# Token layer with combined weights and language-biased top-two low-rank experts

A Trainium2 kernel in raw Bass, and a series of changes to it. Each change is traced through the code, then its result is given.

The kernel first builds a combined weight matrix in four blocks of `c_plain`, using seven block products over 7 * HALF chunk steps, each operand split into a high and a low float32r part. DMA queues load the chunks, ScalarE rounds most of the high parts, VectorE forms the block sums and the low parts, and TensorE accumulates three products per split pair in PSUM. It then walks the tokens two tiles at a time, adding a language bias to the gate logits, choosing two experts per token and mixing in low-rank terms. All buffers are placed by hand, several of them reused, and hand-overs between engines are counted semaphores with explicit waits. GpSimd prepares the identity, the masks and the expert numbers.

## The inputs

The reference program's inputs, by name, type and shape:

~~~text
x: float32 [32, 64, 1024]
itok_B_0_7: int32 [32]
L0_cond_W: float32 [1024, 1024]
L0_cond_Wr: float32 [8, 1024]
L0_cond_A: float32 [8, 16, 1024]
L0_cond_B: float32 [8, 1024, 16]
L0_ffn_W: float32 [1024, 1024]
L0_ffn_b: float32 [1024]
L0_ffn_A: float32 [4, 8, 1024]
L0_ffn_Bm: float32 [4, 1024, 8]
L0_ffn_Wr: float32 [4, 1024]
~~~

## The kernel

This version passes the check below. Parts that the changes do not touch are left out, as marked.

~~~python
import concourse.bass as bass
from concourse import mybir
from contextlib import ExitStack
def adaln_ffn_kernel(nc, part_2, part_1, part_3, part_4, tokens, gate_proj, mix_rows, language, out):
    F32 = mybir.dt.float32
    F32R = mybir.dt.float32r
    I32 = mybir.dt.int32
    U32 = mybir.dt.uint32
    ALU = mybir.AluOpType
    ACT = mybir.ActivationFunctionType
    AX = mybir.AxisListType
    P = 128
    BANK = 512
    D = out.shape[1]
    KC = D // P
    HALF = KC // 2
    TILES = out.shape[0] // P
    PAIRS = TILES // 2
    E1 = 8
    ER1 = gate_proj.shape[2] - E1
    R1 = ER1 // E1
    E2 = 4
    MIX = mix_rows.shape[0]
# ... lines 24 to 26 left out
    LANG_BIAS = 5.0
    HB = part_4.shape[2]
    HZ = D // 2
    HSEC = HB - HZ
    ROWS_A = HALF * P
    MCOLS = 2 * HB
    WIDE = 354
    HTAIL = HB - WIDE
    ZT = HZ - WIDE
    GH = (ER1 + E1) // 2
    NARROW = GH + HTAIL
    GATE_AT = WIDE - GH
    SEC_AT = GH + ZT
    STORED = 3 * P
    CUT = (0, 2 * P, HB)
    WARM_UP = 7
    STEPS_F = 7 * HALF
    RING = 6
    Q_P2, Q_P1, Q_P5, Q_P3, Q_P6, Q_P7, Q_P4 = range(7)
    C21, C11, C12, C22 = range(4)
    B11, B22, B21 = range(3)
    T1, T2, T3, T4 = range(4)
    S2, S1, S3, S4 = range(4)
    S_MADE = {S2: 2, S1: 2, S3: 3, S4: 4}
    S_NO_FIRST = {S2: 1, S1: 2, S3: 3, S4: 4}
    S_NO = {S2: 1, S3: 2, S1: 3, S4: 4}
    BANK_A, BANK_B, BANK_C, BANK_D, BANK_T, BANK_U, BANK_WARM = 3, 0, 1, 2, 4, 7, 7
    BANK_NA, BANK_NB, BANK_NC = 6, 7, 4
    FIRST_BANK = (0, 0, 1, 1)
    SECOND_BANK = (2, 3, 6, 7)
    RT_BANK = 4
    ctx = ExitStack()
    with ctx:
        def sb(name, shape, dt=F32):
            return ctx.enter_context(nc.sbuf_tensor(name, shape, dt))
        def sem(name):
            return ctx.enter_context(nc.semaphore(name))
# ... lines 64 to 68 left out
        with nc.sbuf_tensor("c_plain", [P, 4, HALF, HB], F32) as c_plain:
# ... lines 70 to 95 left out
        with nc.sbuf_tensor("bt_high", [P, KC, P], F32R) as bt_high, \
                nc.sbuf_tensor("bt_low", [P, KC, P], F32R) as bt_low:
            pass
        stage = sb("stage", [P, 2, D])
        IN_W = ROWS_A + P + HB
        with nc.sbuf_tensor("in_1", [P, HALF, IN_W], F32) as in_1, \
                nc.sbuf_tensor("in_2", [P, HALF, IN_W], F32) as in_2, \
                nc.sbuf_tensor("in_3", [P, HALF, 2 * ROWS_A + HB], F32) as in_3, \
                nc.sbuf_tensor("in_4", [P, HALF, HB], F32) as in_4, \
                nc.sbuf_tensor("a_sum", [P, HALF, ROWS_A], F32) as a_sum, \
                nc.sbuf_tensor("a_high", [P, RING, ROWS_A], F32R) as a_high, \
                nc.sbuf_tensor("a_low", [P, RING, ROWS_A], F32R) as a_low, \
                nc.sbuf_tensor("b_high", [P, RING, HB], F32R) as b_high, \
                nc.sbuf_tensor("b_low", [P, RING, HB], F32R) as b_low:
# ... lines 110 to 114 left out
        def block_pair(n, name, highs, lows):
            highs[n] = sb(name + "_high", [P, HALF, WIDE], F32R)
            lows[n] = sb(name + "_low", [P, HALF, WIDE], F32R)
# ... lines 118 to 135 left out
        sums = ctx.enter_context(nc.psum_tensor("sums", [P, 8, BANK], F32))
# ... lines 137 to 149 left out
        A_OF = {Q_P2: a12, Q_P1: a11, Q_P5: s1, Q_P3: s4, Q_P6: s2, Q_P7: s3, Q_P4: a22}
        B_OF = {Q_P2: b21, Q_P1: b11, Q_P5: t1, Q_P3: b22, Q_P6: t2, Q_P7: t3, Q_P4: t4}
        LOW_RANK = {Q_P2: HALF, Q_P1: 0, Q_P5: 0, Q_P3: HALF}
        low_rank_in = {Q_P2: in_2[:, :, ROWS_A + HB:IN_W], Q_P1: in_1[:, :, ROWS_A + HB:IN_W]}
        gate_in = c_plain[:, C12, :, :].rearrange("p k c -> p (k c)")[:, 0:KC * (ER1 + E1)]
        mix_in = c_plain[0:MIX, C12, :, :].rearrange("p k c -> p (k c)")[:, KC * (ER1 + E1):KC * (ER1 + E1) + D]
        c0_sum = c_plain[:, C22, 0, :]
        tn_high = {T1: t_narrow[:, C22, :, 0:NARROW], T2: ct_high[:, 0:HALF, 1, :],
                   T3: t_narrow[:, C11, :, 0:NARROW], T4: t_narrow[:, C12, :, NARROW:2 * NARROW]}
        tn_low = {T1: t_narrow[:, C21, :, 0:NARROW], T2: ct_low[:, 0:HALF, 1, :],
                  T3: t_narrow[:, C12, :, 0:NARROW], T4: t_narrow[:, C22, :, NARROW:2 * NARROW]}
        cn_high = {B11: ct_high[:, 0:HALF, 0, :], B21: ct_high[:, HALF:KC, 0, :], B22: ct_high[:, HALF:KC, 1, :]}
        cn_low = {B11: ct_low[:, 0:HALF, 0, :], B21: ct_low[:, HALF:KC, 0, :], B22: ct_low[:, HALF:KC, 1, :]}
        TN_ORDER = (T1, T3, T2, T4)
        here_1 = [sem(f"here_1_{k}") for k in range(HALF)]
        here_2 = [sem(f"here_2_{k}") for k in range(HALF)]
        here_3 = [sem(f"here_3_{k}") for k in range(HALF)]
        here_4 = [sem(f"here_4_{k}") for k in range(HALF)]
        here_2_first = [sem(f"here_2_first_{i}") for i in range(3)]
        gate_here = sem("gate_here")
        mix_here = sem("mix_here")
        lang_here = sem("lang_here")
        ident_made = sem("ident_made")
        mask_made = sem("mask_made")
        expert_made = sem("expert_made")
        first_high = sem("first_high")
        first_b_high = sem("first_b_high")
        first_low = sem("first_low")
        second_a_high = sem("second_a_high")
        second_b_high = sem("second_b_high")
        second_b_low = sem("second_b_low")
        op_a_high = sem("op_a_high")
        op_b_high = sem("op_b_high")
        op_split = sem("op_split")
        f_s1 = sem("f_s1")
        f_s2 = sem("f_s2")
        f_s3 = sem("f_s3")
        f_s4 = sem("f_s4")
        f_t1 = sem("f_t1")
        f_t2 = sem("f_t2")
        f_t3 = sem("f_t3")
        f_t4 = sem("f_t4")
# ... lines 192 to 277 left out
        c_done = sem("c_done")
        d_done = sem("d_done")
        tails_out = sem("tails_out")
        a_out = sem("a_out")
        b_out = sem("b_out")
        c_out = sem("c_out")
        d_out = sem("d_out")
        stored = [sem("stored_0"), sem("stored_1")]
        stored_a = sem("stored_a")
        tails_copied = sem("tails_copied")
        ones_made = sem("ones_made")
        s_first = stage[:, :, :].rearrange("p t (h k c) -> p (t h) k c", h=2, c=P)
        def as_f32(t):
            return t.bitcast(F32)
        def bank(n, a=0, b=WIDE):
            return sums[:, n, a:b]
        def narrow_bank(n):
            return sums[:, n, 0:NARROW]
        def tails(a, b):
            return sums[:, BANK_T:BANK_T + 2, 0:2 * NARROW].rearrange("p t (h c) -> p t h c", h=2)[:, :, :, a:b]
        def tail_of_tile(t, a, b):
            return sums[:, BANK_T + t, 0:2 * NARROW].rearrange("p (h c) -> p h c", h=2)[:, :, a:b]
        def z_of(t, a, b):
            return t.rearrange("p (h c) -> p h c", h=2)[:, :, a:b]
        rows_tail = rows[:, :, :].rearrange("p t (h c) -> p t h c", h=2)[:, :, :, WIDE:HZ]
        def wide_at(h):
            return slice(h * HZ, h * HZ + WIDE)
        def row_tile(dt):
            at = (dt + 2) % HALF * P
            return slice(at, at + P)
        def of_step(n):
            return n // HALF, n % HALF
        def row_sums(dt, p, a=0, b=None):
            b = CUT[p + 1] - CUT[p] if b is None else b
            if p == 0:
                return sums[:, FIRST_BANK[dt], dt % 2 * CUT[1] + a:dt % 2 * CUT[1] + b]
            return sums[:, SECOND_BANK[dt], a:b]
        def rt_sums(p, a=0, b=None):
            b = CUT[p + 1] - CUT[p] if b is None else b
            return sums[:, RT_BANK + p, a:b]
        def two_tiles(lower, p):
            if p == 0:
                return sums[:, FIRST_BANK[2 * lower], :].rearrange("p (t c) -> p t c", t=2)
            n = SECOND_BANK[2 * lower]
            return sums[:, n:n + 2, 0:HB - CUT[1]]
        def two_rows(c, lower, p):
            return c_plain[:, c, 2 * lower:2 * lower + 2, CUT[p]:CUT[p + 1]]
        def wide_of(c):
            return c_plain[:, c, :, 0:WIDE]
        def tail_of(c):
            return c_plain[:, c, :, WIDE:HB]
        def tail_part(t, c):
            h = HALF if c in (C21, C22) else 0
            return t[:, h:h + HALF, 1 if c in (C12, C22) else 0, GH:NARROW]
        def narrow_of(c):
            return c_plain[:, c, :, GATE_AT:HB]
        def ut_plain_at(partitions, c, n):
            h, c = divmod(c, P // 2)
            return narrow[partitions, :, h, c:c + n]
        def ut_plain_half(h):
            return narrow[:, :, h, 0:P // 2]
        def half_of(t, h):
            return t[:, :, h * P // 2:(h + 1) * P // 2]
        def stored_at(h):
            return slice(h * HZ, h * HZ + STORED)
        def sync_program(sp):
# ... lines 344 to 349 left out
            for k in range(HALF):
                sp.dma_start(in_3[:, k, :], part_3[k]).then_inc(here_3[k], 16)
            for k in range(HALF):
                sp.dma_start(in_4[:, k, :], part_4[k]).then_inc(here_4[k], 16)
            sp.dma_start(gate_in, gate_proj.rearrange("p k c -> p (k c)")).then_inc(gate_here, 16)
            sp.dma_start(mix_in, mix_rows).then_inc(mix_here, 16)
            sp.dma_start(lang_i[:, :], language).then_inc(lang_here, 16)
            for odd in range(2):
                sp.dma_start(rows[:, odd, :], tokens[odd]).then_inc(x_here[odd], 16)
            def load_pair(j):
                sp.wait_ge(s_made, 4 * j)
                for odd in range(2):
                    sp.wait_ge(x_split[odd], j)
                    sp.dma_start(stage[:, odd, :], tokens[2 * j + odd]).then_inc(x_here[odd], 16)
            def store(j):
                sp.wait_ge(tails_out, j + 1)
                sp.wait_ge(a_out, j + 1)
                sp.wait_ge(c_out, j + 1)
                sp.dma_start(out[bass.ds(2 * j * P, P), :], rows[:, 0, :]).then_inc(stored[0], 16)
                sp.wait_ge(b_out, j + 1)
                sp.wait_ge(d_out, j + 1)
                sp.dma_start(out[bass.ds((2 * j + 1) * P, P), :], rows[:, 1, :]).then_inc(stored[1], 16)
            def store_last(j):
                def block_out(t, h):
                    at = stored_at(h)
                    return sp.dma_start(out[(2 * j + t) * P:(2 * j + t + 1) * P, at], rows[:, t, at])
                def tail_out(t):
                    return sp.dma_start(z_of(out[(2 * j + t) * P:(2 * j + t + 1) * P, :], STORED, HZ),
                                        z_of(rows[:, t, :], STORED, HZ))
                sp.wait_ge(tails_out, j + 1)
                tail_out(0).then_inc(stored[0], 16)
                tail_out(1).then_inc(stored[1], 16)
# ... lines 382 to 400 left out
            store_last(PAIRS - 1)
        def gpsimd_program(pool):
            nc.gpsimd.memset(ident[:, :], 0.0).then_inc(ident_made, 1)
            pool.wait_ge(ident_made, 1)
            nc.gpsimd.affine_select(out=ident[:, :], in_=ident[:, :], compare_op=ALU.not_equal, fill=1.0,
                                    base=0, pattern=[[-1, P]], channel_multiplier=1).then_inc(ident_made, 1)
            nc.gpsimd.iota(expert_no[:, :], pattern=[[1, E1]], base=0, channel_multiplier=0,
                           allow_small_or_imprecise_dtypes=True).then_inc(expert_made, 1)
            nc.gpsimd.memset(mix_is_low[:, :], 0.0).then_inc(mask_made, 1)
            pool.wait_ge(mask_made, 1)
            nc.gpsimd.memset(mix_is_low[2 * ER2:3 * ER2, :], 1.0).then_inc(mask_made, 1)
            pool.wait_ge(mask_made, 2)
            nc.gpsimd.affine_select(out=mix_is_low[:, :], in_=mix_is_low[:, :], compare_op=ALU.not_equal, fill=1.0,
                                    base=-(MIX - 1), pattern=[[0, 1]], channel_multiplier=1).then_inc(mask_made, 1)
            pool.wait_ge(mask_made, 3)
            nc.gpsimd.tensor_scalar(mix_sign[:, :], mix_is_low[:, :], -2.0, 1.0, ALU.mult, ALU.add)\
                .then_inc(mask_made, 1)
        def scalar_program(act):
            act.dma_start(in_2[:, 0, ROWS_A:ROWS_A + CUT[1]], part_2[0, :, ROWS_A:ROWS_A + CUT[1]])\
                .then_inc(here_2_first[1], 16)
            act.dma_start(in_2[:, 0, ROWS_A + CUT[1]:IN_W], part_2[0, :, ROWS_A + CUT[1]:IN_W])\
                .then_inc(here_2_first[2], 16)
            def copy(out_, in_):
                return nc.scalar.activation(out_, in_, ACT.Copy)
            act.wait_ge(here_2_first[0], 16)
            copy(a_high[:, 0, 2 * P:ROWS_A], a12[:, 0, 2 * P:ROWS_A]).then_inc(first_high, 1)
            act.wait_ge(here_2[0], 16)
            copy(a_high[:, 0, 0:2 * P], a12[:, 0, 0:2 * P]).then_inc(first_high, 1)
            act.wait_ge(here_2_first[2], 16)
            copy(b_high[:, 0, CUT[1]:HB], b21[:, 0, CUT[1]:HB]).then_inc(first_high, 1)
            copy(bt_high[:, HALF, :], low_rank_in[Q_P2][:, 0, :]).then_inc(first_high, 1)
            def round_step(n):
# ... lines 433 to 439 left out
                elif q == Q_P5:
                    act.wait_ge(f_s1, k + 1)
                    act.wait_ge(f_t1, k + 1)
                elif q == Q_P3:
                    act.wait_ge(f_s4, k + 1)
                    act.wait_ge(here_4[k], 16)
                elif q == Q_P6:
                    act.wait_ge(f_s2, k + 1)
                    act.wait_ge(f_t2, k + 1)
                elif q == Q_P7:
                    act.wait_ge(f_s3, k + 1)
# ... lines 451 to 461 left out
            def copy_out(q, c):
                for lower in range(2):
                    act.wait_ge(lower_done if lower else upper_done, q + 1)
                    for p in range(2):
                        copy(two_rows(c, lower, p), two_tiles(lower, p)).then_inc(copied_out, 1)
            def round_x(j, odd, x=stage):
                act.wait_ge(x_here[odd], 16 * j + 16)
                copy(st_high[:, odd, :, :].rearrange("p k c -> p (k c)"), x[:, odd, :]).then_inc(x_rounded[odd], 1)
            def round_s(j, n, plain=s_plain):
                act.wait_ge(s_made, 4 * j + S_MADE[n])
                copy(s_high[:, n, :, :], plain[:, n, :, :]).then_inc(s_rounded, 1)
            def round_tail(c):
                copy(tail_part(ct_high, c), tail_of(c)).then_inc(ct_rounded, 1)
            def round_block(n, c):
                copy(cw_high[n][:, :, :], wide_of(c)).then_inc(cw_rounded, 1)
            def round_t(n, c):
                copy(t_high[n][:, :, :], wide_of(c)).then_inc(t_rounded, 1)
# ... lines 479 to 492 left out
            act.wait_ge(gate_here, 16)
            copy(ct_high[:, :, :, 0:GH], gate_in.rearrange("p (k h c) -> p k h c", k=KC, h=2)).then_inc(gate_high, 1)
            round_step(14)
            act.wait_ge(mix_here, 16)
# ... lines 497 to 508 left out
            copy(c0_high[:, 1, 0:CUT[1]], rt_sums(0))
            copy(c0_high[:, 1, CUT[1]:HB], rt_sums(1)).then_inc(c0_rounded, 1)
            act.wait_ge(op_split, Q_P7 * HALF)
            round_step(20)
# ... lines 513 to 542 left out
            def round_tn(n, made):
                act.wait_ge(made, 1)
                copy(tn_high[n], narrow_of(C12 if n == T3 else C11)).then_inc(tn_rounded, 1)
            def round_next(j, n, done):
                act.wait_ge(done, j)
                round_s(j, n)
            def pair(j, first=False, second=False, last=False):
# ... lines 550 to 557 left out
                if steady:
                    act.wait_ge(tails_out, j)
                    act.wait_ge(p1n_done, j - 1)
                    copy(narrow[:, 1, 0, :], narrow_bank(BANK_NA)).then_inc(r1n_read, 1)
# ... lines 562 to 599 left out
                act.wait_ge(v_turned, j + 1)
                copy(vt[2 * ER2:3 * ER2, :, :], vt_plain[0:ER2, :, :])
                copy(vt[0:ER2, :, :], vt_plain[0:ER2, :, :]).then_inc(v_rounded, 1)
                if not first and not last:
                    round_next(j + 1, S3, p7_done)
                if not steady:
                    if not first:
                        act.wait_ge(stored[0], 16 * j)
                    act.wait_ge(tails_done, j + 1)
                    copy(rows_tail, tails(GH, SEC_AT)).then_inc(tails_copied, 1)
                if not last:
                    act.wait_ge(p4_done, j + 1)
                    round_x(j + 1, 1)
                if not first:
                    act.wait_ge(stored[0], 16 * j)
                act.wait_ge(a_done, j + 1)
                copy(rows[:, 0, wide_at(0)], bank(BANK_A)).then_inc(a_out, 1)
                if first:
                    round_next(j + 1, S2, p6_done)
# ... lines 619 to 626 left out
            act.wait_ge(a_out, PAIRS)
            act.wait_ge(tails_out, PAIRS)
            act.dma_start(out[(TILES - 2) * P:(TILES - 1) * P, stored_at(0)], rows[:, 0, stored_at(0)])\
                .then_inc(stored_a, 16)
        def vector_program(dve):
            dve.wait_ge(ident_made, 2)
            nc.vector.tensor_scalar(vt[3 * ER2:MIX, :, :], ident[3 * ER2:MIX, :].unsqueeze(1).to_broadcast([2, 2, P]),
                                    0.0, 1.0, ALU.mult, ALU.add).then_inc(ones_made, 1)
            def low_part(dst, src, high):
                return nc.vector.tensor_tensor(dst, src, as_f32(high), ALU.subtract)
            def minus(dst, a, b):
                return nc.vector.tensor_tensor(dst, a, b, ALU.subtract)
            dve.wait_ge(here_2_first[1], 16)
# ... lines 640 to 647 left out
            dve.wait_ge(first_high, 3)
            low_part(b_low[:, 0, CUT[1]:HB], b21[:, 0, CUT[1]:HB], b_high[:, 0, CUT[1]:HB]).then_inc(first_low, 1)
            dve.wait_ge(first_high, 4)
            low_part(bt_low[:, HALF, :], low_rank_in[Q_P2][:, 0, :], bt_high[:, HALF, :]).then_inc(op_split, 1)
            def split_step(n):
                q, k = of_step(n)
                dve.wait_ge(op_a_high, n)
                low_part(a_low[:, n % RING, :], A_OF[q][:, k, :], a_high[:, n % RING, :])
                if q in (Q_P2, Q_P1):
                    c = LOW_RANK[q] + k
                    low_part(bt_low[:, c, :], low_rank_in[q][:, k, :], bt_high[:, c, :])
                dve.wait_ge(op_b_high, n - 1)
                low_part(b_low[:, n % RING, :], B_OF[q][:, k, :], b_high[:, n % RING, :]).then_inc(op_split, 1)
            def add_identity(c):
                diagonal = c_plain[:, c, :, :].rearrange("p k c -> p (k c)")
                first = diagonal[:, 0:(HALF - 1) * (HB + P)].rearrange("p (k c) -> p k c", c=HB + P)[:, :, 0:P]
                last = diagonal[:, (HALF - 1) * (HB + P):(HALF - 1) * (HB + P) + P]
                nc.vector.tensor_tensor(first, first, ident[:, :].unsqueeze(1).to_broadcast([P, HALF - 1, P]), ALU.add)
                return nc.vector.tensor_tensor(last, last, ident[:, :], ALU.add)
            def make_s1_t1(k):
                dve.wait_ge(here_3[k], 16)
                nc.vector.tensor_tensor(s1[:, k, :], a21[:, k, :], a22[:, k, :], ALU.add).then_inc(f_s1, 1)
                minus(t1[:, k, :], b12[:, k, :], b11[:, k, :]).then_inc(f_t1, 1)
            def make_s2(k):
                dve.wait_ge(f_s1, k + 1)
                minus(s2[:, k, :], s1[:, k, :], a11[:, k, :]).then_inc(f_s2, 1)
            def make_s4(k, n=1):
                dve.wait_ge(f_s2, k + n)
                minus(s4[:, k:k + n, :], a12[:, k:k + n, :], s2[:, k:k + n, :]).then_inc(f_s4, n)
            def make_t2(k, n=1):
                for i in range(k, k + n):
                    dve.wait_ge(here_4[i], 16)
                dve.wait_ge(f_t1, k + n)
                minus(t2[:, k:k + n, :], b22[:, k:k + n, :], t1[:, k:k + n, :]).then_inc(f_t2, n)
            def make_s3():
                dve.wait_ge(f_s1, HALF)
                minus(s3, a11, a21).then_inc(f_s3, HALF)
            def make_t3():
                dve.wait_ge(f_t1, HALF)
                minus(t3, b22, b12).then_inc(f_t3, HALF)
            def make_t4():
                dve.wait_ge(f_t2, HALF)
                minus(t4, b21, t2).then_inc(f_t4, HALF)
            def add_out(q, c, lower, onto):
                if lower:
                    dve.wait_ge(stepped, (q + 1) * HALF)
                else:
                    dve.wait_ge(upper_done, q + 1)
                for p in range(2):
                    nc.vector.tensor_tensor(two_rows(c, lower, p), two_tiles(lower, p), two_rows(onto, lower, p),
                                            ALU.add).then_inc(added_out, 1)
            def split_x(j, odd, x=stage):
                dve.wait_ge(x_rounded[odd], j + 1)
                low_part(st_low[:, odd, :, :].rearrange("p k c -> p (k c)"), x[:, odd, :],
                         st_high[:, odd, :, :].rearrange("p k c -> p (k c)")).then_inc(x_split[odd], 1)
            def split_s(j, n, plain=s_plain, no=S_NO):
                dve.wait_ge(s_rounded, 4 * j + no[n])
                low_part(s_low[:, n, :, :], plain[:, n, :, :], s_high[:, n, :, :]).then_inc(s_split, 1)
            TAIL_ORDER = (C11, C12, C22, C21)
            def add_s(j, n, plain, x=stage):
                def block_of(odd, h):
                    return x[:, odd, h * HALF * P:(h + 1) * HALF * P]
                def s_of(n):
                    return plain[:, n, :, :].rearrange("p k c -> p (k c)")
                if n == S1:
# ... lines 713 to 715 left out
                    dve.wait_ge(x_here[1], 16 * j + 16)
                    nc.vector.tensor_tensor(s_of(S1), block_of(1, 0), block_of(1, 1), ALU.add).then_inc(s1_made, 1)
                elif n == S2:
                    dve.wait_ge(s1_made, j + 1)
                    minus(s_of(S2), s_of(S1), block_of(0, 0)).then_inc(s_made, 2)
                elif n == S3:
                    minus(s_of(S3), block_of(0, 0), block_of(1, 0)).then_inc(s_made, 1)
                else:
                    dve.wait_ge(s_made, 4 * j + 2)
                    minus(s_of(S4), block_of(0, 1), s_of(S2)).then_inc(s_made, 1)
            MADE = (S1, S2, S3, S4)
            def split_tail(c):
                dve.wait_ge(ct_rounded, TAIL_ORDER.index(c) + 1)
                low_part(tail_part(ct_low, c), tail_of(c), tail_part(ct_high, c)).then_inc(ct_split, 1)
            def split_block(n, c):
                dve.wait_ge(cw_rounded, n + 1)
                low_part(cw_low[n][:, :, :], wide_of(c), cw_high[n][:, :, :]).then_inc(cw_split, 1)
            def split_t(n, c):
                dve.wait_ge(t_rounded, n + 1)
                low_part(t_low[n][:, :, :], wide_of(c), t_high[n][:, :, :]).then_inc(t_split, 1)
            def make_t(dst, a, b, made):
                minus(wide_of(dst), wide_of(a), wide_of(b)).then_inc(made, 1)
            dve.wait_ge(here_2[1], 16)
            nc.vector.tensor_copy(b_high[:, 1, :], b21[:, 1, :]).then_inc(second_b_high, 1)
            dve.wait_ge(second_b_high, 1)
            low_part(b_low[:, 1, :], b21[:, 1, :], b_high[:, 1, :]).then_inc(second_b_low, 1)
            dve.wait_ge(op_a_high, 1)
            low_part(a_low[:, 1, :], a12[:, 1, :], a_high[:, 1, :])
            low_part(bt_low[:, HALF + 1, :], low_rank_in[Q_P2][:, 1, :], bt_high[:, HALF + 1, :]).then_inc(op_split, 1)
            for n in range(2, 8):
                split_step(n)
            make_s1_t1(0)
            make_s1_t1(1)
            split_step(8)
            make_s1_t1(2)
            split_step(9)
            make_s1_t1(3)
            split_step(10)
            for k in range(3):
                make_s2(k)
            make_s4(0)
            split_step(11)
            make_s2(3)
            make_s4(1, 3)
            make_t2(0)
            dve.wait_ge(rt_read, 1)
            dve.wait_ge(stepped, (Q_P1 + 1) * HALF)
            nc.vector.tensor_tensor(c0_sum[:, 0:CUT[1]], rt_sums(0), c0_sum[:, 0:CUT[1]], ALU.add).then_inc(c0_added, 1)
            nc.vector.tensor_tensor(c0_sum[:, CUT[1]:HB], rt_sums(1), c0_sum[:, CUT[1]:HB], ALU.add)\
                .then_inc(c0_added, 1)
            make_t2(1)
            dve.wait_ge(c0_rounded, 1)
            low_part(c0_low[:, 0, :], c0_sum, c0_high[:, 0, :]).then_inc(c0_split, 1)
            split_step(12)
            make_t2(2, 2)
            split_step(13)
            make_s3()
            dve.wait_ge(gate_high, 1)
            low_part(ct_low[:, :, :, 0:GH], gate_in.rearrange("p (k h c) -> p k h c", k=KC, h=2),
                     ct_high[:, :, :, 0:GH]).then_inc(gate_split, 1)
            split_step(14)
            dve.wait_ge(copied_out, 4 * (Q_P1 + 1))
            nc.vector.tensor_tensor(c_plain[:, C11, :, :], c_plain[:, C11, :, :], c_plain[:, C21, :, :], ALU.add)\
                .then_inc(c11_made, 1)
            dve.wait_ge(c11_made, 1)
            add_identity(C11).then_inc(c11_made, 1)
            dve.wait_ge(mix_high, 1)
            dve.wait_ge(mask_made, 4)
            nc.vector.tensor_scalar(mix_in, mix_in, mix_is_low[0:MIX, 0:1], None, ALU.mult).then_inc(mix_masked, 1)
            dve.wait_ge(mix_masked, 1)
            nc.vector.scalar_tensor_tensor(out=mix[:, :], in0=as_f32(mix[:, :]), scalar=mix_sign[0:MIX, 0:1],
                                           in1=mix_in, op0=ALU.mult, op1=ALU.add).then_inc(mix_split, 1)
            split_step(15)
            make_t3()
            dve.wait_ge(lang_here, 16)
            dve.wait_ge(expert_made, 1)
            nc.vector.tensor_copy(lang_f[:, :], lang_i[:, :]).then_inc(vec, 1)
            dve.wait_ge(vec, 1)
            nc.vector.tensor_tensor(lang_bias[:, :, :], lang_f[:, :].unsqueeze(2).to_broadcast([P, TILES, E1]),
                                    expert_no[:, :].unsqueeze(1).to_broadcast([P, TILES, E1]),
                                    ALU.is_equal).then_inc(vec, 1)
            dve.wait_ge(vec, 2)
            nc.vector.tensor_scalar(lang_bias[:, :, :], lang_bias[:, :, :], LANG_BIAS, None, ALU.mult)\
                .then_inc(vec, 1)
            VEC_START = 3
            split_tail(C11)
            split_step(16)
            make_t4()
            for n in range(17, 20):
                split_step(n)
            dve.wait_ge(copied_out, 4 * (Q_P5 + 1))
            add_identity(C22).then_inc(ident_added, 1)
            dve.wait_ge(stepped, (Q_P3 + 1) * HALF)
            for n in MADE:
                add_s(0, n, s_first, rows)
            dve.wait_ge(c0_rounded, 2)
            low_part(c0_low[:, 1, 0:CUT[1]], rt_sums(0), c0_high[:, 1, 0:CUT[1]])
            low_part(c0_low[:, 1, CUT[1]:HB], rt_sums(1), c0_high[:, 1, CUT[1]:HB]).then_inc(c0_split, 1)
            split_step(20)
            split_x(0, 0, rows)
# ... lines 816 to 849 left out
            def make_tn(dst, a, b, made):
                minus(narrow_of(dst), narrow_of(a), narrow_of(b)).then_inc(made, 1)
            def split_tn(n):
                dve.wait_ge(tn_rounded, TN_ORDER.index(n) + 1)
                low_part(tn_low[n], narrow_of(C12 if n == T3 else C11), tn_high[n]).then_inc(tn_split, 1)
            def add_sums(dst, n, onto):
                return nc.vector.tensor_tensor(dst, n, onto, ALU.add)
            STEPS = 10
            BLOCK = 32
            def turn_u(j):
                dve.wait_ge(u_ready, j + 1)
                for h in range(2):
                    for q in range(h * P // BLOCK // 2, (h + 1) * P // BLOCK // 2):
                        rows_at = slice(q * BLOCK, (q + 1) * BLOCK)
                        for i in range(P // BLOCK):
                            at = slice(i * BLOCK, (i + 1) * BLOCK)
                            ins = nc.vector.transpose(ut_plain_at(at, q * BLOCK, BLOCK), u[rows_at, :, at])
                    ins.then_inc((u_half_turned, u_turned)[h], 1)
            def pair(j, first=False, second=False, last=False):
                steady = not first and not second
                turning = steady and not last
                base = STEPS * j + VEC_START
                step = [0]
                def link(ins):
                    step[0] += 1
                    ins.then_inc(vec, 1)
                    dve.wait_ge(vec, base + step[0])
                def next_s(n):
                    if not last:
                        add_s(j + 1, n, s_plain)
                if not first:
# ... lines 881 to 894 left out
                if steady:
# ... lines 896 to 907 left out
                    add_sums(narrow[:, 0, 1, :], narrow_bank(BANK_NC), narrow[:, 0, 1, :]).then_inc(n12_out, 1)
                    dve.wait_ge(n11_out, j - 1)
                    dve.wait_ge(r22n_read, j - 1)
                    dve.wait_ge(n21_out, j - 1)
                    dve.wait_ge(n12_out, j - 1)
                    gate_logits = narrow[:, :, :, GH - E1 // 2:GH]
                else:
                    dve.wait_ge(narrow_ready, j + 1)
                    gate_logits = tails(GH - E1 // 2, GH)
                link(nc.vector.tensor_tensor(
                    logits[:, :, :].rearrange("p t (h e) -> p t h e", h=2), gate_logits,
                    lang_bias[:, bass.ds(2 * j, 2), :].rearrange("p t (h e) -> p t h e", h=2), ALU.add))
                dve.sem_inc(carried, 1)
                nc.vector.max(top[:, 0, :], logits[:, 0, :])
                link(nc.vector.max(top[:, 1, :], logits[:, 1, :]))
                dve.sem_inc(carried, 1)
                nc.vector.max_index(top_at[:, 0, :], top[:, 0, :], logits[:, 0, :])
                nc.vector.max_index(top_at[:, 1, :], top[:, 1, :], logits[:, 1, :]).then_inc(top_ready, 1)
                dve.wait_ge(top_ready, j + 1)
                link(nc.vector.tensor_copy(top_at_f[:, :, :], top_at[:, :, 0:2]))
                dve.wait_ge(pair_exp_ready, j + 1)
                link(nc.vector.tensor_scalar(pair_half[:, :], pair_exp[:, :], 0.5, 0.5, ALU.mult, ALU.add))
                nc.vector.reciprocal(pair_scale[:, :], pair_half[:, :])
                nc.vector.tensor_scalar(gate_second[:, 0, :], expert_no[:, :], top_at_f[:, 0, 1:2],
                                        pair_exp[:, 0:1], ALU.is_equal, ALU.mult)
                link(nc.vector.tensor_scalar(gate_second[:, 1, :], expert_no[:, :], top_at_f[:, 1, 1:2],
                                             pair_exp[:, 1:2], ALU.is_equal, ALU.mult))
                nc.vector.scalar_tensor_tensor(out=gates[:, 0, :], in0=expert_no[:, :], scalar=top_at_f[:, 0, 0:1],
                                               in1=gate_second[:, 0, :], op0=ALU.is_equal, op1=ALU.add)
# ... lines 937 to 939 left out
                HE = E1 // 2
# ... lines 941 to 952 left out
                def add_u3():
                    if not first:
                        dve.wait_ge(stored[1], 16 * j)
                    dve.wait_ge(p7_done, j + 1)
                    add_sums(rows[:, 1, wide_at(1)], bank(BANK_B), rows[:, 1, wide_at(0)]).then_inc(u3_read, 1)
                def add_r22():
                    dve.wait_ge(u3_read, j + 1)
                    dve.wait_ge(p5_done, j + 1)
                    add_sums(rows[:, 1, wide_at(1)], bank(BANK_C), rows[:, 1, wide_at(1)]).then_inc(r22_read, 1)
# ... lines 962 to 1025 left out
                    split_x(j + 1, 0)
                if first:
                    next_s(S1)
                    next_s(S2)
                if second:
                    split_s(j + 1, S2)
                if steady:
                    dve.wait_ge(tails_done, j + 1)
                    add_sums(rows_tail, tails(GH, SEC_AT), narrow[:, :, :, GH:SEC_AT]).then_inc(tails_out, 1)
                else:
                    dve.wait_ge(tails_copied, j + 1)
                    dve.sem_inc(tails_out, 1)
                if second:
                    split_s(j + 1, S3)
                if first:
                    next_s(S3)
                    next_s(S4)
                dve.wait_ge(r22_read, j + 1)
                dve.wait_ge(d_done, j + 1)
                add_sums(rows[:, 1, wide_at(1)], bank(BANK_D), rows[:, 1, wide_at(1)]).then_inc(d_out, 1)
                dve.wait_ge(b_done, j + 1)
# ... lines 1047 to 1062 left out
        def tensor_program(pe):
            def mm(out_, lhs, rhs, start=False, stop=False):
                return nc.tensor.matmul(out_, lhs, rhs, start=start, stop=stop, skip_group_check=True)
            def pe_loop(start, end):
                return nc.Fori(start, end, engines=(mybir.EngineType.PE,), hint_back_edge=True)
            HH, HL, LH = range(3)
# ... lines 1069 to 1072 left out
            BEGINS = (Q_P2, Q_P1, Q_P6)
            RT_BEGINS = (Q_P2, Q_P1)
            def rows_product(n, dt, p, kind):
                q, k = of_step(n)
                lhs = (a_high, a_high, a_low)[kind]
                rhs = (b_high, b_low, b_high)[kind]
                return mm(row_sums(dt, p), lhs[:, n % RING, row_tile(dt)], rhs[:, n % RING, CUT[p]:CUT[p + 1]],
                          start=q in BEGINS and k == 0 and kind == HH and (p == 1 or dt % 2 == 0))
            def tiles_product(n, lower, p):
                for kind in (HH, HL, LH):
                    for dt in (2 * lower, 2 * lower + 1):
                        last = rows_product(n, dt, p, kind)
                return last
# ... lines 1086 to 1122 left out
            for n in range(2, STEPS_F):
# ... lines 1124 to 1137 left out
                if q in LOW_RANK:
                    if k == 0 and q in (Q_P1, Q_P5):
                        pe.wait_ge(*((rt_read, 1) if q == Q_P1 else (c0_added, 2)))
                    last = low_rank_product(n)
                last.then_inc(stepped, 1)
# ... lines 1143 to 1145 left out
            def tail(odd, chunks):
                for k in chunks:
                    for kind in (HH, HL, LH):
                        lhs = (st_high, st_high, st_low)[kind]
                        rhs = (ct_high, ct_low, ct_high)[kind]
                        last = mm(tail_of_tile(odd, 0, NARROW), lhs[:, odd, k, :], rhs[:, k, :, :],
                                  start=k == 0 and kind == HH, stop=k == KC - 1 and kind == LH)
                return last
# ... lines 1154 to 1161 left out
            def of_x(n, odd, h, b_high, b_low, fresh):
                return wide(n, st_high, st_low, (odd, h * HALF), b_high, b_low, fresh)
            def of_s(n, s, b_high, b_low, fresh):
                return wide(n, s_high, s_low, (s, 0), b_high, b_low, fresh)
# ... lines 1166 to 1173 left out
            def narrow_of_x(n, odd, h, b_high, b_low, fresh):
                return narrow_product(n, st_high, st_low, (odd, h * HALF), b_high, b_low, fresh)
            def narrow_of_s(n, s, b_high, b_low, fresh):
                return narrow_product(n, s_high, s_low, (s, 0), b_high, b_low, fresh)
            def lora(n, t, h, fresh=False):
                for i, (lhs, rhs) in enumerate(((ut_high, c0_high), (ut_high, c0_low), (ut_low, c0_high))):
                    last = mm(bank(n), lhs[:, t, :], rhs[:, h, 0:WIDE], start=fresh and i == 0)
                return last
            def lora_tail(t, fresh):
                for i, (lhs, rhs) in enumerate(((ut_high, c0_high), (ut_high, c0_low), (ut_low, c0_high))):
                    last = mm(tail_of_tile(t, GH, NARROW), lhs[:, t, :], rhs[:, :, WIDE:HB], start=fresh and i == 0)
                return last
            def mixed(n, t, h):
                return mm(bank(n), vt[:, t, :], mix[:, wide_at(h)])
            def mixed_tails(j):
                pe.wait_ge(vt_ready, j + 1)
                for t in range(2):
                    last = mm(tail_of_tile(t, GH, SEC_AT), vt[:, t, :], z_of(mix[:, :], WIDE, HZ))
                last.then_inc(tails_done, 1)
            def product_5(j, first=False):
                if first:
                    pe.wait_ge(t_split, T1 + 1)
                pe.wait_ge(s_split, 4 * j + (S_NO_FIRST if first else S_NO)[S1])
                if not first:
                    pe.wait_ge(c_out, j)
                of_s(BANK_C, S1, t_high[T1], t_low[T1], True).then_inc(p5_done, 1)
            def narrow_products(j):
# ... lines 1201 to 1208 left out
                narrow_of_s(BANK_NB, S3, tn_high[T3], tn_low[T3], False).then_inc(p7n_done, 1)
                pe.wait_ge(tails_out, j)
                pe.wait_ge(s_split, 4 * j + S_NO[S1])
                narrow_of_s(BANK_NC, S1, tn_high[T1], tn_low[T1], True).then_inc(p5n_done, 1)
# ... lines 1213 to 1217 left out
            def product_3(j):
                pe.wait_ge(s_split, 4 * j + 4)
                pe.wait_ge(r22_read, j + 1)
                of_s(BANK_C, S4, cw_high[B22], cw_low[B22], False).then_inc(p3_done, 1)
            def pair(j, first=False, second=False, last=False):
# ... lines 1223 to 1236 left out
                else:
                    pe.wait_ge(tails_out, j)
                    pe.wait_ge(x_split[0], j + 1)
                    tail(0, range(KC))
# ... lines 1241 to 1256 left out
                def turn_u():
                    pe.wait_ge(u_ready, j + 1)
                    for t in range(2):
                        last = nc.tensor.transpose(ut_psum[:, t, :], u[:, t, :], ident[:, :])
                    last.then_inc(u_turned, 1)
                def small_y():
                    pe.wait_ge(ut_low_ready, j + 1)
                    for t in range(2):
                        last = lora_tail(t, steady)
                    last.then_inc(y_small_ready, 1)
# ... lines 1267 to 1322 left out
        def last_stores(sp):
            sp.wait_ge(stored_a, 16)
            sp.wait_ge(stored[0], 16 * (PAIRS + 1))
            sp.wait_ge(stored[1], 16 * (PAIRS + 2))
        last_stores(nc.sync)
def kernel(**inputs):
# ... lines 1329 to 1331 left out
    P = 128
    x = np.asarray(inputs["x"])
    batch, seq, D = x.shape
    KC = D // P
    H = D // 2
# ... lines 1337 to 1345 left out
    def chunks(*parts):
        return np.concatenate(parts, axis=1).reshape(H // P, P, -1)
    def turned(block):
        return np.roll(block, 2 * P, axis=1)
# ... lines 1350 to 1364 left out
    args = [nc.dram_tensor(n, a.shape, mybir.dt.from_np(a.dtype), kind="ExternalInput").ap()
            for n, a in arrays.items()]
    out = nc.dram_tensor("out", (tokens, D), mybir.dt.float32, kind="ExternalOutput").ap()
# ... lines 1368 to 1371 left out
~~~

## The check

Each version is built for the chip and then run in the instruction-level simulator with its race detector on. The run must end, and the outputs must be finite and agree with the reference within bounds. A version can fail by a data race (a PSUM bank conflict among them), a semaphore race, a deadlock, NaN or inf, wrong values, a read of memory that it has not written, or a refusal by the build. The simulator fills memory that was never written with NaN and refuses most reads of bytes that still belong to an earlier tile.

## Change 1, to the kernel above

~~~diff
--- before.py
+++ after.py
@@ -43,7 +43,7 @@
     STEPS_F = 7 * HALF
     RING = 6
     Q_P2, Q_P1, Q_P5, Q_P3, Q_P6, Q_P7, Q_P4 = range(7)
-    C21, C11, C12, C22 = range(4)
+    C22, C11, C12, C21 = range(4)
     B11, B22, B21 = range(3)
     T1, T2, T3, T4 = range(4)
     S2, S1, S3, S4 = range(4)
@@ -169,6 +169,8 @@
         gate_here = sem("gate_here")
         mix_here = sem("mix_here")
         lang_here = sem("lang_here")
+        lang_made = sem("lang_made")
+        lang_matched = sem("lang_matched")
         ident_made = sem("ident_made")
         mask_made = sem("mask_made")
         expert_made = sem("expert_made")
@@ -284,7 +286,6 @@
         d_out = sem("d_out")
         stored = [sem("stored_0"), sem("stored_1")]
         stored_a = sem("stored_a")
-        tails_copied = sem("tails_copied")
         ones_made = sem("ones_made")
         s_first = stage[:, :, :].rearrange("p t (h k c) -> p (t h) k c", h=2, c=P)
         def as_f32(t):
@@ -415,6 +416,11 @@
             pool.wait_ge(mask_made, 3)
             nc.gpsimd.tensor_scalar(mix_sign[:, :], mix_is_low[:, :], -2.0, 1.0, ALU.mult, ALU.add)\
                 .then_inc(mask_made, 1)
+            pool.wait_ge(lang_here, 16)
+            nc.gpsimd.tensor_copy(lang_f[:, :], lang_i[:, :]).then_inc(lang_made, 1)
+            pool.wait_ge(lang_matched, 1)
+            nc.gpsimd.tensor_scalar(lang_bias[:, :, :], lang_bias[:, :, :], LANG_BIAS, None, ALU.mult)\
+                .then_inc(lang_made, 1)
         def scalar_program(act):
             act.dma_start(in_2[:, 0, ROWS_A:ROWS_A + CUT[1]], part_2[0, :, ROWS_A:ROWS_A + CUT[1]])\
                 .then_inc(here_2_first[1], 16)
@@ -606,7 +612,7 @@
                     if not first:
                         act.wait_ge(stored[0], 16 * j)
                     act.wait_ge(tails_done, j + 1)
-                    copy(rows_tail, tails(GH, SEC_AT)).then_inc(tails_copied, 1)
+                    copy(rows_tail, tails(GH, SEC_AT)).then_inc(tails_out, 1)
                 if not last:
                     act.wait_ge(p4_done, j + 1)
                     round_x(j + 1, 1)
@@ -787,17 +793,11 @@
                                            in1=mix_in, op0=ALU.mult, op1=ALU.add).then_inc(mix_split, 1)
             split_step(15)
             make_t3()
-            dve.wait_ge(lang_here, 16)
+            dve.wait_ge(lang_made, 1)
             dve.wait_ge(expert_made, 1)
-            nc.vector.tensor_copy(lang_f[:, :], lang_i[:, :]).then_inc(vec, 1)
-            dve.wait_ge(vec, 1)
             nc.vector.tensor_tensor(lang_bias[:, :, :], lang_f[:, :].unsqueeze(2).to_broadcast([P, TILES, E1]),
                                     expert_no[:, :].unsqueeze(1).to_broadcast([P, TILES, E1]),
-                                    ALU.is_equal).then_inc(vec, 1)
-            dve.wait_ge(vec, 2)
-            nc.vector.tensor_scalar(lang_bias[:, :, :], lang_bias[:, :, :], LANG_BIAS, None, ALU.mult)\
-                .then_inc(vec, 1)
-            VEC_START = 3
+                                    ALU.is_equal).then_inc(lang_matched, 1)
             split_tail(C11)
             split_step(16)
             make_t4()
@@ -868,7 +868,7 @@
             def pair(j, first=False, second=False, last=False):
                 steady = not first and not second
                 turning = steady and not last
-                base = STEPS * j + VEC_START
+                base = STEPS * j
                 step = [0]
                 def link(ins):
                     step[0] += 1
@@ -914,6 +914,8 @@
                 else:
                     dve.wait_ge(narrow_ready, j + 1)
                     gate_logits = tails(GH - E1 // 2, GH)
+                if first:
+                    dve.wait_ge(lang_made, 2)
                 link(nc.vector.tensor_tensor(
                     logits[:, :, :].rearrange("p t (h e) -> p t h e", h=2), gate_logits,
                     lang_bias[:, bass.ds(2 * j, 2), :].rearrange("p t (h e) -> p t h e", h=2), ALU.add))
@@ -1032,9 +1034,6 @@
                 if steady:
                     dve.wait_ge(tails_done, j + 1)
                     add_sums(rows_tail, tails(GH, SEC_AT), narrow[:, :, :, GH:SEC_AT]).then_inc(tails_out, 1)
-                else:
-                    dve.wait_ge(tails_copied, j + 1)
-                    dve.sem_inc(tails_out, 1)
                 if second:
                     split_s(j + 1, S3)
                 if first:
~~~

The change moves the `lang_f` copy and the `LANG_BIAS` scaling to GpSimd, drops `VEC_START`, swaps the indices `C21` and `C22`, and has ScalarE increment `tails_out` in place of `tails_copied`. Two things are to be checked: whether `lang_made` and `lang_matched` order every access to `lang_f` and `lang_bias` across both engines, and whether each wait on `vec` matches its increments with `base = STEPS * j`.

SP's load of `lang_i` raises `lang_here` to 16, and GpSimd waits for that before it writes `lang_f` and brings `lang_made` to 1. VectorE waits `lang_made` 1 and `expert_made` 1, writes `lang_bias` with `ALU.is_equal`, and raises `lang_matched`. GpSimd waits for that, scales `lang_bias` in place and brings `lang_made` to 2. The first pair waits `dve.wait_ge(lang_made, 2)` before its logits add, and later pairs follow on the same engine. Every access is thus ordered. GpSimd reaches these lines after its `mask_made` work, which needs nothing from VectorE, so no circle of waits forms.

The setup used to add 3 to `vec`, and `VEC_START = 3` stood in `base`. All three increments go to other semaphores, and the 3 leaves `base` with them. In pair 0 the first `link` makes `vec` 1 and waits for 0 + 1; STEPS = 10 is unchanged for later pairs.

The old `add_identity`, like every other printed use of `c_plain`, picks its block by name, so the index swap moves whole blocks together with their readers. In the non-steady pairs `tails_out` now rises on completion of ScalarE's `copy(rows_tail, ...)`, the event `tails_copied` used to report, and TensorE's waits for `tails_out` >= j before it reuses bank 4 keep the counts in pair order.

Verdict: it passes the check.

Result: the version passed the check.

## Change 2, to the kernel above

~~~diff
--- before.py
+++ after.py
@@ -668,17 +668,16 @@
                 dve.wait_ge(here_3[k], 16)
                 nc.vector.tensor_tensor(s1[:, k, :], a21[:, k, :], a22[:, k, :], ALU.add).then_inc(f_s1, 1)
                 minus(t1[:, k, :], b12[:, k, :], b11[:, k, :]).then_inc(f_t1, 1)
-            def make_s2(k):
-                dve.wait_ge(f_s1, k + 1)
-                minus(s2[:, k, :], s1[:, k, :], a11[:, k, :]).then_inc(f_s2, 1)
+            def make_s2(k, n=1):
+                dve.wait_ge(f_s1, k + n)
+                minus(s2[:, k:k + n, :], s1[:, k:k + n, :], a11[:, k:k + n, :]).then_inc(f_s2, n)
             def make_s4(k, n=1):
                 dve.wait_ge(f_s2, k + n)
                 minus(s4[:, k:k + n, :], a12[:, k:k + n, :], s2[:, k:k + n, :]).then_inc(f_s4, n)
-            def make_t2(k, n=1):
-                for i in range(k, k + n):
-                    dve.wait_ge(here_4[i], 16)
-                dve.wait_ge(f_t1, k + n)
-                minus(t2[:, k:k + n, :], b22[:, k:k + n, :], t1[:, k:k + n, :]).then_inc(f_t2, n)
+            def make_t2(k):
+                dve.wait_ge(here_4[k], 16)
+                dve.wait_ge(f_t1, k + 1)
+                minus(t2[:, k, :], b22[:, k, :], t1[:, k, :]).then_inc(f_t2, 1)
             def make_s3():
                 dve.wait_ge(f_s1, HALF)
                 minus(s3, a11, a21).then_inc(f_s3, HALF)
@@ -767,7 +766,8 @@
             dve.wait_ge(c0_rounded, 1)
             low_part(c0_low[:, 0, :], c0_sum, c0_high[:, 0, :]).then_inc(c0_split, 1)
             split_step(12)
-            make_t2(2, 2)
+            make_t2(2)
+            make_t2(3)
             split_step(13)
             make_s3()
             dve.wait_ge(gate_high, 1)
~~~

The change gives `make_s2` an optional chunk count, takes that count away from `make_t2`, and replaces `make_t2(2, 2)` by two single-chunk calls. Two things are to be checked: whether the single-chunk `make_t2` calls wait on the right `here_4[k]` and `f_t1` values and bring `f_t2` to every awaited count, and whether the unchanged `make_s2` calls keep their slices, `f_s1` waits and `f_s2` increments.

SP loads each chunk with `sp.dma_start(in_4[:, k, :], part_4[k]).then_inc(here_4[k], 16)`, so a wait of 16 on `here_4[k]` stands for that chunk alone. `make_s1_t1(0)` to `make_s1_t1(3)` come earlier in VectorE's program and add 1 each to `f_t1`, so `f_t1` >= k + 1 covers chunk k of `t1`. The calls are now `make_t2(0)`, `make_t2(1)`, `make_t2(2)` and `make_t2(3)`, each adding 1, and `f_t2` ends at 4 = HALF as it did with the step of 2. ScalarE awaits `f_t2` >= k + 1 for `Q_P6`, and `make_t4` awaits HALF. VectorE's queue is strict FIFO, as the Trainium skill's page "PSUM — Partial Sum Buffer" states, so count k + 1 stands for chunks 0 to k.

`make_s2` is called as `make_s2(k)` for k = 0, 1, 2 and as `make_s2(3)`, always with n = 1. The slice k:k + 1 is chunk k, the wait is `f_s1` >= k + 1 and the increment is 1. `f_s2` therefore passes through 1, 2, 3 and 4, which are the counts `make_s4(0)`, `make_s4(1, 3)` and ScalarE await.

Verdict: it passes the check.

Result: the version passed the check.

## Change 3, to the kernel above

~~~diff
--- before.py
+++ after.py
@@ -756,7 +756,8 @@
             make_s4(0)
             split_step(11)
             make_s2(3)
-            make_s4(1, 3)
+            for k in range(1, HALF):
+                make_s4(k)
             make_t2(0)
             dve.wait_ge(rt_read, 1)
             dve.wait_ge(stepped, (Q_P1 + 1) * HALF)
~~~

The change replaces the call `make_s4(1, 3)` by a loop that calls `make_s4(k)` once for each `k` from 1 to `HALF - 1`. Two things are to be checked: whether each call's wait of `k + 1` on `f_s2` covers the chunk of `s2` that it reads, and whether the calls together write every remaining chunk of `s4` and bring `f_s4` to the counts its readers await.

`make_s2(k)` writes `s2[:, k, :]` and adds 1 to `f_s2`; VectorE issues it for k = 0, 1, 2 and then for 3, all ahead of the loop. The new calls wait for `f_s2` >= 2, 3 and 4, and each reads only `s2[:, k:k + 1, :]` and `a12[:, k:k + 1, :]`. The Trainium skill's page "PSUM — Partial Sum Buffer" gives VectorE a strict FIFO queue and says an engine-attached update fires on completion. Count k + 1 therefore means that chunk k of `s2` is written. The single call waited for 4 before all three chunks; chunk 1 needs only 2. Every awaited increment belongs to an earlier instruction of the same program, so no wait can hang.

`make_s4(0)` has written chunk 0 and raised `f_s4` to 1. The loop runs over k = 1, 2, 3 with HALF = 4, writes `s4[:, k:k + 1, :]` and adds 1 each time, so `f_s4` reaches 2, 3 and 4 where it jumped from 1 to 4 before. ScalarE's `Q_P3` steps wait `act.wait_ge(f_s4, k + 1)`. Each such count now follows the write of chunk k, and the total of 4 is the same.

Verdict: it passes the check.

Result: the version passed the check.
